# Rescheduling of normalisation row work, softmax-denominator sums and FFN weight fetches in the static job plan

A Trainium2 kernel in raw Bass, reviewed for correctness before it was run.

## The reference

~~~python
import numpy as np
import jax
import jax.numpy as jnp
def _softmax(x, axis=-1):
    return jax.nn.softmax(x, axis=axis)
def _gelu(x):
    return jax.nn.gelu(x, approximate=True)
def _silu(x):
    return jax.nn.silu(x)
def _sigmoid(x):
    return jax.nn.sigmoid(x)
def _layernorm(x, axis=-1, eps=1e-05):
    m = jnp.mean(x, axis=axis, keepdims=True)
    v = jnp.var(x, axis=axis, keepdims=True)
    return (x - m) / jnp.sqrt(v + eps)
def _scatter_add(tgt, idx, src, axis=0):
    return tgt.at[idx].add(src)
def _segment_sum(src, seg, n):
    return jax.ops.segment_sum(src, seg, n)
kernel_name = 'mk_sandwich_d1_jaxref_r4_4a7449'
def setup_inputs(seed: int=0):
    np.random.seed(seed)
    _w = jnp.asarray
    def _L0_attn_setup():
        import jax, jax.numpy as jnp
        import numpy as np
        import math
        HIDDEN = 512
        NUM_HEADS = 16
        HEAD_SIZE = HIDDEN // NUM_HEADS
        BATCH = 2
        SEQ = 512
        key = jax.random.key(seed)
        k_x, k_wq, k_bq, k_wo, k_bo = jax.random.split(key, 5)
        scale_in = 1.0 / math.sqrt(HIDDEN)
        return {'x': jax.random.normal(k_x, (BATCH, SEQ, HIDDEN), dtype=jnp.float32), 'Wqkv': jax.random.normal(k_wq, (HIDDEN, 3 * HIDDEN), dtype=jnp.float32) * scale_in, 'bqkv': jax.random.normal(k_bq, (3 * HIDDEN,), dtype=jnp.float32) * 0.01, 'Wo': jax.random.normal(k_wo, (HIDDEN, HIDDEN), dtype=jnp.float32) * scale_in, 'bo': jax.random.normal(k_bo, (HIDDEN,), dtype=jnp.float32) * 0.01}
    _L0_attn_in = _L0_attn_setup()
    def _L0_ffn_setup():
        import jax, jax.numpy as jnp
        import numpy as np
        ZERO_POINT = 128.0
        def _dequant(wq, scale):
            return (wq.astype(jnp.float32) - ZERO_POINT) * scale[:, None]
        key = jax.random.key(seed)
        ks = jax.random.split(key, 7)
        H, I = (512, 2048)
        B, S = (2, 512)
        hidden_state = jax.random.normal(ks[0], (B, S, H), dtype=jnp.float32)
        gate_w = jax.random.randint(ks[1], (I, H), 0, 64, dtype=jnp.int32)
        up_w = jax.random.randint(ks[2], (I, H), 0, 64, dtype=jnp.int32)
        down_w = jax.random.randint(ks[3], (H, I), 0, 64, dtype=jnp.int32)
        gate_scale = jax.random.uniform(ks[4], (I,), dtype=jnp.float32) * 0.02
        up_scale = jax.random.uniform(ks[5], (I,), dtype=jnp.float32) * 0.02
        down_scale = jax.random.uniform(ks[6], (H,), dtype=jnp.float32) * 0.02
        return {'hidden_state': hidden_state, 'gate_w': gate_w, 'gate_scale': gate_scale, 'up_w': up_w, 'up_scale': up_scale, 'down_w': down_w, 'down_scale': down_scale}
    _L0_ffn_in = _L0_ffn_setup()
    _d = {'L0_attn_x': _L0_attn_in['x'], 'L0_attn_Wqkv': _L0_attn_in['Wqkv'], 'L0_attn_bqkv': _L0_attn_in['bqkv'], 'L0_attn_Wo': _L0_attn_in['Wo'], 'L0_attn_bo': _L0_attn_in['bo'], 'L0_ffn_gate_w': _L0_ffn_in['gate_w'], 'L0_ffn_gate_scale': _L0_ffn_in['gate_scale'], 'L0_ffn_up_w': _L0_ffn_in['up_w'], 'L0_ffn_up_scale': _L0_ffn_in['up_scale'], 'L0_ffn_down_w': _L0_ffn_in['down_w'], 'L0_ffn_down_scale': _L0_ffn_in['down_scale']}
    _x0 = _d['L0_attn_x']
    _d['L0_attn_x'] = jax.random.normal(jax.random.fold_in(jax.random.key(seed), 1), (4, 1024, 512), dtype=_x0.dtype)
    del _x0
    return _d
def reference(L0_attn_x, L0_attn_Wqkv, L0_attn_bqkv, L0_attn_Wo, L0_attn_bo, L0_ffn_gate_w, L0_ffn_gate_scale, L0_ffn_up_w, L0_ffn_up_scale, L0_ffn_down_w, L0_ffn_down_scale):
    def _L0_attn_ref(x, Wqkv, bqkv, Wo, bo):
        import jax, jax.numpy as jnp
        import numpy as np
        import math
        HIDDEN = 512
        NUM_HEADS = 16
        HEAD_SIZE = HIDDEN // NUM_HEADS
        BATCH = 2
        SEQ = 512
        b, s, _ = x.shape
        kqv = x @ Wqkv + bqkv
        kqv = kqv.reshape(b, s, 3, NUM_HEADS, HEAD_SIZE)
        q = kqv[:, :, 0]
        k = kqv[:, :, 1]
        v = kqv[:, :, 2]
        scores = jnp.einsum('bsnh,btnh->bnst', k, q) / math.sqrt(HEAD_SIZE)
        ones = jnp.ones_like(scores)
        scores = jnp.triu(scores) + -10000.0 * jnp.tril(ones, k=-1)
        attn = jax.nn.softmax(scores, axis=2)
        out = jnp.einsum('bnkq,bknh->bqnh', attn, v)
        out = out.reshape(b, s, NUM_HEADS * HEAD_SIZE)
        return out @ Wo + bo
    def _L0_ffn_ref(hidden_state, gate_w, gate_scale, up_w, up_scale, down_w, down_scale):
        import jax, jax.numpy as jnp
        import numpy as np
        ZERO_POINT = 128.0
        def _dequant(wq, scale):
            return (wq.astype(jnp.float32) - ZERO_POINT) * scale[:, None]
        Wg = _dequant(gate_w, gate_scale)
        Wu = _dequant(up_w, up_scale)
        Wd = _dequant(down_w, down_scale)
        g = jnp.einsum('bsh,ih->bsi', hidden_state, Wg)
        u = jnp.einsum('bsh,ih->bsi', hidden_state, Wu)
        h = jax.nn.silu(g) * u
        return jnp.einsum('bsi,hi->bsh', h, Wd)
    x = L0_attn_x
    x = x + _layernorm(_L0_attn_ref(_layernorm(x, axis=-1), L0_attn_Wqkv, L0_attn_bqkv, L0_attn_Wo, L0_attn_bo), axis=-1)
    x = x + _layernorm(_L0_ffn_ref(_layernorm(x, axis=-1), L0_ffn_gate_w, L0_ffn_gate_scale, L0_ffn_up_w, L0_ffn_up_scale, L0_ffn_down_w, L0_ffn_down_scale), axis=-1)
    return x
_drawn_inputs = setup_inputs
def setup_inputs(seed=0):
    import zlib
    import numpy as np
    out = dict(_drawn_inputs(seed))
    spreads = {}
    factors = {}
    for name, (base, spread) in spreads.items():
        noise = np.random.default_rng([zlib.crc32(name.encode()), seed]).standard_normal(out[name].shape)
        drawn = base * np.exp(spread * noise) if base else spread * noise
        out[name] = jnp.asarray(drawn.astype(out[name].dtype))
    for name, factor in factors.items():
        out[name] = (out[name] * factor).astype(out[name].dtype)
    return out
~~~

## The kernel before

This version passed the check below.

Parts that the change does not touch are left out, as marked.

~~~python
from contextlib import ExitStack
import concourse.bass as bass
from concourse import mybir
from concourse.alu_op_type import AluOpType as ALU
F32 = mybir.dt.float32
F32R = mybir.dt.float32r
F16 = mybir.dt.float16
BF16 = mybir.dt.bfloat16
I32 = mybir.dt.int32
ACT = mybir.ActivationFunctionType
AX = mybir.AxisListType
B, S, D = 4, 1024, 512
NH, HD = 16, 32
I = 2048
EPS = 1e-5
NG = 4 * B
NT = B * S // 128
XS = 1024.0
T = 4096.0
MROW = 32768.0
HBOUND = (128.0 * D) ** 2
HMAX = 60000.0
TERMS = ((0, 0), (1, 0), (0, 1))
STEPS = [(j, kb) for j in range(2) for kb in range(4 * j + 3)]
NS = len(STEPS)
# ... lines 26 to 32 left out
FFN = [(4, c) for c in range(8)] + [(2 * m + half, c) for half in range(2) for m in range(2) for c in range(4)]
RAW = [1 if i < 8 else (i + 2) % 4 for i in range(len(FFN))]
RAW_NO = [RAW[:i + 1].count(RAW[i]) for i in range(len(FFN))]
RAW_BEFORE = [max([k for k in range(i) if RAW[k] == RAW[i]], default=None) for i in range(len(FFN))]
BY = ["act"] * 10 + ["pool"] * 10 + ["dve"] * 4
SUMS = NG - 2
def first_den(n, j):
    return 4 * j if n < SUMS else 0
def staged(kinds, items):
    n = len(kinds)
    return [[(kinds[s], items[i - s]) for s in reversed(range(n)) if 0 <= i - s < len(items)]
            for i in range(len(items) + n - 1)]
LOTS = [[(2, 0, 384, 0)], [(1, 0, 256, 0), (0, 0, 128, 256)], [(3, 0, 512, 0)], [(6, 512, 384, 0)],
        [(5, 512, 256, 0), (4, 512, 128, 256)], [(4, 0, 512, 0)], [(5, 0, 512, 0)], [(6, 0, 512, 0)],
        [(7, 0, 512, 0)], [(7, 512, 512, 0)]]
EARLY = 2
def pooled(n, s):
    return n % 4 == 2 and (s < 4 or s == NS - 1)
def diagonal(qb, k0, w):
    return k0 + w == (qb + 1) * 128
LN1 = ("ln1_stats", "ln1_norm", "ln1_turn")
LN2 = ("wo_stats", "wo_z", "residual", "norm2", "turn2")
DEV_FOR = {"ln1_norm": "ln1_stats", "wo_z": "wo_stats", "norm2": "residual"}
def with_dev(job):
    return [("dev", DEV_FOR[job[0]], job[1]), job] if job[0] in DEV_FOR else [job]
def projections(n):
    b, g = divmod(n, 4)
    out = {}
    if n + 2 < NG:
        for i, s in enumerate(((0, 2, 3, 7) if b else (1, 3, 7, 9), (0, 1, 2, 3), (1, 3, 7, 9), (1, 2, 3, 8))[g]):
            out[s] = ("qk", n + 2, i % 2, i // 2)
    if n == 0:
        for i, s in enumerate((0, 2, 5, 8)):
            out[s] = ("vproj", 4 + i)
    if b + 1 < B:
        first = 8 * b + 8 + (0, 0, 2, 7)[g]
        for i, s in enumerate(((), (7, 9), (0, 2, 4, 6, 8), (0,))[g]):
            out[s] = ("vproj", first + i)
    if g == 3:
        for i, s in enumerate((5, 7, 9)):
            out[s] = ("woproj", 8 * b + i)
    elif b > 0 and g < 2:
        for i, s in enumerate(((1, 5, 8, 9), (5,))[g]):
            out[s] = ("woproj", 8 * b - 8 + (3, 7)[g] + i)
    return out
def adding(step):
    return step < NS * SUMS and 5 <= step % NS <= 7
def row_work():
    room = {}
    for n in range(NG):
        for s, (j, kb) in enumerate(STEPS):
            room[NS * n + s] = 18 - (24 if s in (0, 3) else 10 if s == NS - EARLY else 0)
        for s, job in projections(n).items():
            room[NS * n + s] += 19 if job[0] == "qk" else 12
    cost = {"ln1_stats": 9, "ln1_turn": 7, "wo_stats": 9, "residual": 17, "turn2": 7}
    chains = []
    for n in range(NG):
        b, g = divmod(n, 4)
        chains += [(NS * n + s + 1, LN2, job[1]) for s, job in projections(n).items() if job[0] == "woproj"]
        if g == 1 and b + 1 < B:
            chains += [(NS * n + (0, 1, 2, 3, 4, 5, 6, 7)[k], LN1, 8 * b + 8 + k) for k in range(8)]
    at = {}
    untaken = 0
    def free(kind, step):
        return kind in ("ln1_turn", "turn2") and pooled(*divmod(step, NS))
    chains.sort(key=lambda c: (c[1] is LN2, c[0]))
    left = [[first, list(kinds), t] for first, kinds, t in chains]
    for step in range(NS * NG + 24):
        for chain in left:
            ready, kinds, t = chain
            if ready > step or not kinds:
                continue
            kind = kinds[0]
            if kind == "residual" and ("wo_stats", t - 2) in at and at.get(("turn2", t - 2), step) >= step:
                continue
            if kind == "residual" and adding(step):
                continue
            if kind == "ln1_stats" and t >= 10 and at.get(("ln1_norm", t - 2), step) + 2 > step:
                continue
            if kind in ("ln1_norm", "norm2") and untaken == 2 or kind in cost and not free(kind, step) and (
                    room.get(step, 99) < cost[kind]):
                continue
            untaken += {"ln1_norm": 1, "norm2": 1, "ln1_turn": -1, "turn2": -1}.get(kind, 0)
            if kind in cost and step in room and not free(kind, step):
                room[step] -= cost[kind]
            at[kind, t] = step
            chain[0] = step + 1
            kinds.pop(0)
    return at
def products_of(step, n, s):
    if step is None:
        return []
    summed = step[0] < SUMS and step[1] == 1 and step[2] < 4
    out = [] if summed else [("den",) + step]
    out.append(("num",) + step)
    if summed and step[2] > 0:
        out += [("sum",) + step + (h,) for h in (0, 2) if h == 0 or s != 7]
    return out + [("den", n, 1, 0)] * (s == NS - 1 and n < SUMS)
LAST = (124, 125, 126, 127)
def order_of_jobs():
    plan = []
    add = plan.append
    first = [[each for job in lot for each in with_dev(job)] for lot in staged(LN1, list(range(8)))]
    plan += [("load_xs", 0), ("load_xs", 1), ("load_w", 0), ("load_xs", 2), ("load_xs", 3), ("load_bias",)]
    plan += [("load_w", 1), ("load_w", 2), ("load_rows",), ("load_w", 3), ("ones_rows", 1)]
    for t in range(0, 4, 2):
        plan += [("ln1_stats", t), ("ln1_stats", t + 1), ("devs", t)]
    plan += [("ln1_norm", 0), ("ln1_norm", 1), ("ln1_stats", 4), ("ln1_stats", 5), ("devs", 4)]
    plan += [("ln1_turn", 0), ("ln1_norm", 2), ("ln1_turn", 1), ("ln1_norm", 3)]
    plan += [("ln1_stats", 6), ("ln1_stats", 7), ("devs", 6), ("square", 0)]
    plan += [("ln1_turn", 2), ("ln1_norm", 4), ("norms", 0), ("ln1_turn", 3), ("ln1_norm", 5), ("norm_max", 0), ("bias_max",)]
    plan += [("ln1_turn", 4), ("ln1_norm", 6), ("square", 1), ("ln1_turn", 5), ("ln1_norm", 7), ("norms", 1)]
    plan += [("ln1_turn", 6), ("norm_max", 1), ("ln1_turn", 7), ("inverses", 0), ("qk_scale", 0), ("split", 0)]
    plan += [("inverses", 1), ("qk_scale", 1), ("split", 1), ("square", 2), ("qk", 0, 0, 0), ("qk", 0, 1, 0)]
    plan += [("norms", 2), ("norm_max", 2), ("mjob", 0, 0), ("qk", 0, 0, 1), ("square", 3), ("mjob", 0, 1)]
    plan += [("qk", 0, 1, 1), ("inverses", 2), ("split", 2), ("mjob", 0, 2), ("ones_rows", 0), ("packs", 0)]
    fill = [("qk", 1, i % 2, i // 2) for i in range(4)] + [("vproj", t) for t in range(4)]
    for i in range(3, len(LOTS)):
        add(fill.pop(0))
        if i == 4:
            plan += [("norms", 3), ("norm_max", 3), ("load_scales",)]
        if i == 6:
            plan += [("inverses", 3), ("vo_scale",)]
        add(("mjob", 0, i))
    plan += [("mjoin", 0), ("mturn", 0)] + fill
    plan += [("packs", 1), ("load_x", 8), ("load_x", 9)] + [("mjob", 1, i) for i in range(EARLY)]
    rows = {}
    for job, step in row_work().items():
        rows.setdefault(step, []).append(job)
    pend = None
    for n in range(NG):
        b, g = divmod(n, 4)
        if n == NG - 4:
            plan += [("ffn_fetch", 0)]
        if g == 3:
            plan += [("load_xr", 8 * b), ("load_xr", 8 * b + 1)]
        if n == NG - 1:
            add(("load_x2", 0))
        ends = projections(n)
        for s, (j, kb) in enumerate(STEPS):
            here = rows.get(NS * n + s, [])
            add(("step", n, s))
            plan += [("dev", DEV_FOR[job[0]], job[1]) for job in here if job[0] in DEV_FOR]
            lot, of = (s + EARLY, n + 1) if s < NS - EARLY else (s + EARLY - NS, n + 2)
            if of < NG:
                add(("mjob", of, lot))
            plan += [job for job in here if job[0] in ("ln1_turn", "turn2")]
            if (s == 1 and n > 0) or s == 4:
                add(("halve", n if s == 4 else n - 1, 0 if s == 4 else 1))
            products = products_of(pend, n, s)
            if n < NG - 2:
                plan += products
            plan += [("score", n, j, kb, h) for h in range(4)]
            if n < NG - 2 and pend is not None and last(*pend[1:]):
                plan += [("invert",) + pend[:2], ("normalise",) + pend[:2]]
            if s == 7 and n < NG - 2:
                add(("sum",) + pend + (2,))
            if s == NS - EARLY and n + 1 < NG:
                plan += [("mjoin", n + 1), ("mturn", n + 1)]
            if n >= NG - 2:
                plan += products
                if last(*pend[1:]):
                    plan += [("invert",) + pend[:2], ("normalise",) + pend[:2]]
            plan += [job for job in here if job[0] not in ("ln1_turn", "turn2")]
            if n == 0 and s in (3, 4, 5, 6):
                add(("split_o", s - 3))
            if n == 0 and s in (7, 9):
                add(("ffn_scales", s // 8))
            if s in ends:
                add(ends[s])
            if n == NG - 3 and s == 4:
                plan += [("ffn_fetch", 8), ("ffn_fetch", 9)]
            if n == NG - 3 and s == NS - 2:
                plan += [("ffn_fetch", 10)]
            plan += [each for i in range(24) if ffn_step(i) == NS * n + s
                     for each in [("ffn_load", i)] + [("ffn_fetch", k) for k in range(24) if RAW_BEFORE[k] == i]]
            pend = (n, j, kb)
        if n + 2 < NG:
            add(("packs", n + 2))
    plan += [("den",) + pend, ("num",) + pend, ("invert",) + pend[:2], ("normalise",) + pend[:2], ("halve",) + pend[:2]]
    tail = [with_dev(job) for s in range(12) for job in rows.get(NS * NG + s, [])]
    started = max(job[1] for job in plan if job[0] == "woproj") + 1
    left = list(range(started, NT))
    for i in range(2 * len(left) + len(LN2) - 1):
        tail.append([each for k, t in enumerate(left) if 0 <= i - 2 * k <= len(LN2)
                     for each in with_dev(((("woproj",) + LN2)[i - 2 * k], t))])
    plan += [("load_x2", 1), ("load_x1", 0), ("load_x1", 1), ("load_ds",)]
    later = []
    for n in range(128):
        if 3 <= n < 3 + len(tail):
            plan += tail[n - 3]
        add(("gate_up", n))
        if 2 <= n < LAST[0] + 2:
            add(("down", n - 2))
            if (n - 2) % 16 == 15:
                for s in range(4):
                    add(("scale_out", (n - 2) // 16, s))
                    later.append(("finish", (n - 2) // 16, s))
        if later and n % 2:
            add(later.pop(0))
    assert not later
    plan += [("last_down", s, jobs) for s, jobs in ((0, LAST[:3]), (1, LAST[:3]), (0, LAST[3:]), (1, LAST[3:]), (2, LAST),
                                                    (3, LAST))]
    plan += [("scale_out", 7, s) for s in range(4)]
    plan += [("finish", 7, s) for s in range(4)]
    return plan
def ffn_step(i):
    return NS * (NG - 4) + 3 + 2 * i if i < 8 else NS * (NG - 2) - 2 + i - 8
PLAN = order_of_jobs()
def ordinals():
    seen, out = {}, {}
    for job in PLAN:
# ... lines 245 to 247 left out
NO, TOTAL = ordinals()
STAT, DEV, SHIFT = {}, {}, {}
for job in PLAN:
    if job[0] in ("ln1_stats", "wo_stats", "residual"):
        STAT[job] = len(STAT) + 1
    elif job[0] == "dev":
        DEV[job[1:]] = len(DEV) + 1
        SHIFT[job[1:]] = len(SHIFT) + 1
    elif job[0] == "devs":
        for t in (job[1], job[1] + 1):
            DEV["ln1_stats", t] = len(DEV) + 1
            SHIFT["ln1_stats", t] = len(SHIFT) + 1
    elif job[0] == "scale_out" and job[1] == 7 or job[0] == "finish" and job[1] < 7:
        STAT["finish", job[1], job[2]] = len(STAT) + 1
        DEV["finish", job[1], job[2]] = len(DEV) + 1
        if job[1] == 7:
            SHIFT["finish", job[1], job[2]] = len(SHIFT) + 1
STAT_JOB = {no: job for job, no in STAT.items()}
NORMED = {}
for job in PLAN:
    if job[0] in ("ln1_norm", "norm2"):
        NORMED[("ln1_turn" if job[0] == "ln1_norm" else "turn2", job[1])] = len(NORMED) + 1
USE = {no: job for job, no in NORMED.items()}
ON_POOL, now = {}, None
for job in PLAN:
    if job[0] == "step":
        now = job
    elif job[0] in ("ln1_turn", "turn2"):
        ON_POOL[job] = now is not None and pooled(*now[1:])
BANK, FORMER, held = {}, {}, {}
# ... lines 278 to 282 left out
for job in PLAN:
# ... lines 284 to 300 left out
    elif kind == "invert":
        held[7] = job
        if job[2] == 0 and job[1] < SUMS:
            RING.append(7)
        continue
    elif kind == "den":
        if job[3] == first_den(job[1], job[2]):
            FREE = [5]
# ... lines 309 to 324 left out
SMALL = {}
# ... lines 326 to 330 left out
WORK = {"ln1_stats": 9, "wo_stats": 9, "residual": 17, "ln1_turn": 7, "turn2": 7, "vproj": 8, "woproj": 8,
# ... lines 332 to 341 left out
LOT_NO = {job[1:]: NO[job] for job in PLAN if job[0] == "mjob"}
SUMMED = [i for i, (j, kb) in enumerate(STEPS) if j == 1 and kb < 4]
# ... lines 344 to 349 left out
STEP = {(n, j, kb): NS * n + i + 1 for n in range(NG) for i, (j, kb) in enumerate(STEPS)}
DIAG = {step: i + 1 for i, step in enumerate(step for step in STEP if step[2] >= 4 * step[1])}
# ... lines 352 to 362 left out
def build(nc, x, wqkv, bcols, bqkv, wo, bo, wg, wu, gs, us, wd, ds, out):
    ctx = ExitStack()
    with ctx:
# ... lines 366 to 378 left out
        ctx.enter_context(nc.sbuf_tensor("fence", [128, (end - base) // 4 - 32], F32))
        A = Map(base)
        a0 = A.at
        W = [A(f"w{p}", [128, 4, 1536], F16) for p in "hl"]
# ... lines 383 to 386 left out
        V = [V0, A("v1", [128, 8, 512], F32)]
# ... lines 388 to 394 left out
        WO = [A(f"wo{p}", [128, 4, 512], F16) for p in "hl"]
# ... lines 396 to 428 left out
        GU = Bm("gu", [128, 4, 2, I], F16)
# ... lines 430 to 432 left out
        WD = Map(a1 - 16384)("wd", [128, 16, 512], F16)
# ... lines 434 to 449 left out
        ps = ctx.enter_context(nc.psum_tensor("ps", [128, 8, 512], F32))
        NUM, DEN = ps[:, 6, :], ps[:, 7, :]
        x1d = nc.dram_tensor("x1d", (B * S, D), F32, kind="Internal").ap()
        x2d = nc.dram_tensor("x2d", (B * S, 1024), F16, kind="Internal").ap()
        xf = x.rearrange("b s d -> (b s) d")
        of = out.rearrange("b s d -> (b s) d")
        def sem(name):
            return ctx.enter_context(nc.semaphore(name))
# ... lines 458 to 496 left out
        def converted(e, jobs):
            for name in ("act", "pool", "dve"):
                if name in BY[:jobs]:
                    e.wait_ge(s_cv[name], BY[:jobs].count(name))
        def lower_half(no):
            return s_lo[(no - 1) % 2], (no - 9) // 2 + 1
        def lower_half_of_rows(e, engine, job):
            no = NORMED[job]
            k = (no - 1) % 2
            e.wait_ge(s_xh if job[0] == "ln1_turn" else s_x2h, NO[job])
            engine.tensor_tensor(xh[:, k, 1, :], xn[:, k, :], xh[:, k, 0, :], ALU.subtract).then_inc(s_lo[k], 1)
        def halves_sent(e, no):
# ... lines 509 to 526 left out
        SCALED = SMALL[("vo_scale",)]
        def raw_of_ffn(i):
            which, c = FFN[i]
            k = RAW[i]
# ... lines 531 to 536 left out
        def attention_over(e):
            e.wait_ge(s_sc, TOTAL["score"])
            e.wait_ge(s_ex, TOTAL["score"])
            e.wait_ge(s_dg, 2 * len(DIAG))
            e.wait_ge(s_num, TOTAL["num"])
        block = ctx.enter_context(nc.Block())
        @block.sync
        def _(sp):
            e = Engine(sp)
            wv = wqkv.rearrange("(c p) n -> p c n", p=128)
            def load_xr(t):
                e.wait_ge(s_wl, 16)
                if t >= 2:
                    e.wait_ge(d_o1[t % 2], 16 * (t // 2))
                    e.wait_ge(s_xn, NORMED["turn2", t - 2])
                sp.dma_start(xr[:, t % 2, :], xf[t * 128:(t + 1) * 128, :]).then_inc(d_xr[t % 2], 16)
            for job in PLAN:
# ... lines 554 to 558 left out
                elif kind == "load_x" or kind == "ln1_norm" and 8 <= a[0] < NT - 2:
                    t = a[0] if kind == "load_x" else a[0] + 2
                    if t >= 10:
                        e.wait_ge(s_xn, NORMED["ln1_turn", t - 2])
                    sp.dma_start(xin[:, t % 2, :], xf[t * 128:(t + 1) * 128, :]).then_inc(d_x[t % 2], 16)
                elif kind == "load_w":
                    m = a[0]
                    src = wv[:, :, m * 512:(m + 1) * 512] if m < 3 else wo.rearrange("(c p) n -> p c n", p=128)
                    sp.dma_start(rawof(m), src).then_inc(d_w[m], 16)
                elif kind == "load_bias":
                    sp.dma_start(braw[:], bqkv.partition_broadcast(128)).then_inc(d_bias, 16)
# ... lines 570 to 579 left out
                elif kind == "packs":
                    n = a[0]
                    i = n % 2
                    if n >= 2:
                        e.wait_ge(s_sc, NO["score", n - 2, 1, 6, 3])
                    for m, r, p in ((0, 0, 0), (0, 1, 0), (1, 0, 0), (1, 2, 0), (0, 2, 1), (1, 1, 1)):
                        e.wait_ge((s_qh, s_ql)[p], NO["qk", n, m, 1])
# ... lines 587 to 618 left out
                elif kind == "ffn_fetch":
                    i = a[0]
                    if i == 0:
                        e.wait_ge(s_xn, NORMED["ln1_turn", NT - 1])
                    if RAW[i] == 0:
                        e.wait_ge(d_p[0], packed(NG - 2))
                        e.wait_ge(s_mr, reduced(NG - 2, len(LOTS) - 1, 3))
                    if RAW[i] >= 2:
                        e.wait_ge(s_qk, TOTAL["qk"])
                        e.wait_ge(s_v, TOTAL["vproj"])
                    if RAW_BEFORE[i] is not None:
                        k = RAW_BEFORE[i]
                        e.wait_ge(s_cv[BY[k]], BY[:k + 1].count(BY[k]))
                    ra, src, _ = raw_of_ffn(i)
                    sp.dma_start(ra, src).then_inc(d_raw[RAW[i]], 16)
                elif kind == "load_x2" or kind == "gate_up" and a[0] % 16 == 15 and a[0] // 16 + 2 < 8:
                    Tt = a[0] if kind == "load_x2" else a[0] // 16 + 2
# ... lines 636 to 673 left out
        def _(pe):
# ... lines 675 to 685 left out
            for job in PLAN:
# ... lines 687 to 765 left out
                elif kind in ("den", "num"):
# ... lines 767 to 769 left out
                    if kind == "den":
# ... lines 771 to 773 left out
                        if kb < 4 * j and n < SUMS:
                            e.wait_ge(s_sum, NO["sum", n, 1, 3, 2])
                    elif kb == 0 and (n, j) != (0, 0):
                        e.wait_ge(s_at, 2 * n + j)
# ... lines 778 to 781 left out
                    for kb_, at, q0 in blocks(j, kb):
                        if kind == "num":
                            e.wait_ge(s_vw, NO["vproj", b * 8 + kb_])
                        for h in range(4):
                            e.wait_ge(s_ex, NO["score", n, j, kb, h])
                            rows = slice(32 * h, 32 * h + 32)
                            heads = ones[:] if kind == "den" else V[b % 2][:, kb_, g * 128 + 32 * h:g * 128 + 32 * h + 32]
                            mm = pe.matmul((DEN if kind == "den" else NUM)[rows, q0:512], heads,
                                           Pt[:, ks, h, at:at + 512 - q0],
                                           start=kb_ == (first_den(n, j) if kind == "den" else 0),
                                           stop=kb_ == 4 * j + 3)
                    mm.then_inc(s_den if kind == "den" else s_num, 1)
                elif kind == "gate_up":
                    n = a[0]
# ... lines 796 to 835 left out
        def _(act):
            e = Engine(act)
            def normalised(dst, src, job):
                m = (STAT[job] - 1) % 8
                e.wait_ge(s_nb, SHIFT[job])
                return act.activation(dst, src, ACT.Identity, scale=rs[:, m, 1:2], bias=rs[:, m, 2:3])
            def upper_half(no):
                k = (no - 1) % 2
                e.wait_ge(s_xn, no)
                if no > 10:
                    halves_sent(e, no - 2)
                return act.activation(xh[:, k, 0, :], xn[:, k, :], ACT.Copy)
            for job in PLAN:
                kind, a = job[0], job[1:]
                if kind == "square":
                    m = a[0]
                    e.wait_ge(d_w[m], 16)
                    act.activation(sq[:, :, m * 512:(m + 1) * 512], rawof(m), ACT.Square).then_inc(s_sq, 1)
                elif kind == "split_o":
                    c = a[0]
                    e.wait_ge(s_pn, pn(3, 2))
                    act.activation(WO[0][:, c, :], woraw[:, c, :], ACT.Copy, scale=N_(15, 16)).then_inc(s_wh, 1)
                elif kind == "split":
                    m = a[0]
                    e.wait_ge(s_pn, pn(m, 2))
                    for c in range(4):
                        act.activation(halves(m)[0][:, c, :], rawof(m)[:, c, :], ACT.Copy, scale=N_(12 + m, 13 + m)
                                       ).then_inc(s_wh, 1)
                elif kind in ("ln1_norm", "norm2"):
                    t = a[0]
                    no = NORMED["ln1_turn" if kind == "ln1_norm" else "turn2", t]
                    if 2 < no <= 10:
                        e.wait_ge(s_tr, NO[USE[no - 2]])
                    elif no > 10:
                        e.wait_ge(*lower_half(no - 2))
                    src, of_stats = (rows1(t), "ln1_stats") if kind == "ln1_norm" else (xr[:, t % 2, :], "residual")
                    normalised(xn[:, (no - 1) % 2, :], src, (of_stats, t)).then_inc(s_xn, 1)
                elif kind == "wo_z":
                    t = a[0]
                    normalised(yt[:, t % 2, :], yt[:, t % 2, :], ("wo_stats", t)).then_inc(s_z, 1)
                elif kind == "ln1_turn":
                    t = a[0]
                    if t < 8:
                        e.wait_ge(s_tr, NO[job])
                        act.activation(xT[:, t, 0, :, :], ps[:, BANK[job], :].rearrange("p (c n) -> p c n", c=4),
                                       ACT.Copy).then_inc(s_xh, 1)
                    else:
                        upper_half(NORMED[job]).then_inc(s_xh, 1)
                elif kind == "halve":
                    n, j = a
                    e.wait_ge(s_small, SCALED)
                    e.wait_ge(s_at, NO[job])
                    act.activation(rec[:], rec[:], ACT.Identity, bias=bvcol[:, n % 4:n % 4 + 1]).then_inc(s_ab, 1)
                elif kind == "turn2":
                    upper_half(NORMED[job]).then_inc(s_x2h, 1)
                elif kind == "qk":
# ... lines 892 to 896 left out
                    if n >= 2:
                        e.wait_ge(d_p[n % 2], packed(n - 2))
                        e.wait_ge(s_mx, reduced(n - 2, len(LOTS) - 1, 3))
                    e.wait_ge(s_qk, NO[job])
                    act.activation(stage[:, m, 0, j * 512:(j + 1) * 512], bk, ACT.Identity, scale=N_(32 + m, 33 + m),
                                   bias=abcol[:, 4 * m + g:4 * m + g + 1]).then_inc(s_qh, 1)
                    if NO[job] > 2:
                        e.wait_ge(s_ql, NO[job] - 2)
                    act.activation(tq[:, (NO[job] - 1) % 2, :], bk, ACT.Identity, scale=N_(32 + m, 33 + m),
                                   bias=abcol[:, 4 * m + g:4 * m + g + 1]).then_inc(s_tq, 1)
                elif kind == "vproj":
                    t = a[0]
                    b = t // 8
                    e.wait_ge(s_small, SCALED)
                    if b == 1:
                        e.wait_ge(s_us, 2)
                    if b >= 2:
                        e.wait_ge(s_num, STEP[4 * (b - 2) + 3, 1, 6])
                    e.wait_ge(s_v, NO[job])
                    act.activation(V[b % 2][:, t % 8, :], ps[:, BANK[job], :], ACT.Copy, scale=c_v).then_inc(s_vw, 1)
                elif kind == "score":
                    n, j, kb, h = a
                    step = STEP[a[:3]]
                    off = begin(j, kb)
                    e.wait_ge(s_small, SCALED)
                    if BEFORE[step] is not None:
                        before = divmod(BEFORE[step] - 1, NS)
                        e.wait_ge(s_num, BEFORE[step])
                        if before[0] >= SUMS:
                            pass
                        elif before[1] == SUMMED[0]:
                            e.wait_ge(s_den, NO["den", before[0], 1, 0])
                        elif before[1] in SUMMED:
                            e.wait_ge(s_sum, NO[("sum", before[0]) + STEPS[before[1]] + (h // 2 * 2,)])
                    e.wait_ge(s_sc, NO[job])
                    act.activation(Pt[:, PBUF[step], h, off:512], ps[:, BANK[job], off:512], ACT.Exp, scale=esc
                                   ).then_inc(s_ex, 1)
                elif kind == "ffn_load" and BY[a[0]] == "act":
                    i = a[0]
                    if FFN[i][0] == 4:
                        e.wait_ge(s_num, STEP[11, 1, 6])
                    else:
                        e.wait_ge(s_qk, TOTAL["qk"])
                        e.wait_ge(s_v, TOTAL["vproj"])
                    e.wait_ge(d_raw[RAW[i]], 16 * RAW_NO[i])
                    ra, _, dst = raw_of_ffn(i)
                    act.activation(dst, ra, ACT.Copy, bias=-128.0).then_inc(s_cv["act"], 1)
                elif kind == "gate_up":
                    n = a[0]
                    i = n % 16
                    e.wait_ge(s_us, 7)
                    if n == 0:
                        attention_over(e)
                    elif n >= 2:
                        e.wait_ge(s_hf, n - 1)
                    e.wait_ge(s_g, n + 1)
                    act.activation(sg[:, n % 2, :], ps[:, BANK["gate", n], :], ACT.Silu, scale=gsc[:, i:i + 1]
                                   ).then_inc(s_sg, 1)
                    if n >= 4:
                        e.wait_ge(s_dwn, down_value(n - 4))
                    e.wait_ge(s_hf, n + 1)
                    act.activation(hh[:, n % 4, :], hf[:, n % 2, :], ACT.Copy).then_inc(s_hh, 1)
                elif kind == "finish" and a[0] == 7:
                    s = a[1]
                    e.wait_ge(s_y, 4 * 7 + s + 1)
                    normalised(yy[:, s, :], yy[:, s, :], job).then_inc(s_z2, 1)
        @block.vector
        def _(dve):
            e = Engine(dve)
            def stats(src, job):
                no = STAT[job]
                if no > 3:
                    e.wait_ge(s_mv, no - 3)
                dve.bn_stats(st[:, (no - 1) % 3, :], src).then_inc(s_st, 1)
                e.wait_ge(s_st, no)
                if no > 8:
                    e.wait_ge(*used(no - 8))
                dve.bn_aggr(mv[:, (no - 1) % 8, :], st[:, (no - 1) % 3, :]).then_inc(s_mv, 1)
            def normalised(dst, src, job):
                m = (STAT[job] - 1) % 8
                e.wait_ge(s_rs, DEV[job])
                return dve.tensor_scalar(dst, src, mv[:, m, 0:1], rs[:, m, 1:2], ALU.subtract, ALU.mult)
            for job in PLAN:
                kind, a = job[0], job[1:]
                if kind == "ln1_stats":
# ... lines 982 to 986 left out
                    stats(rows1(t), job)
                elif kind == "ln1_turn" and a[0] < 8:
                    t = a[0]
                    e.wait_ge(s_xh, NO[job])
                    dve.tensor_tensor(xT[:, t, 1, :, :], ps[:, BANK[job], :].rearrange("p (c n) -> p c n", c=4),
                                      xT[:, t, 0, :, :], ALU.subtract).then_inc(s_xl, 1)
                elif kind in ("ln1_turn", "turn2") and not ON_POOL[job]:
                    lower_half_of_rows(e, dve, job)
                elif kind == "bias_max":
# ... lines 996 to 1074 left out
                elif kind == "mjoin":
                    n = a[0]
                    of_all = mcol[:, n % 2, 0:32].rearrange("p (h q) -> p h q", h=4)[:, :, 4:8]
                    e.wait_ge(s_mr, reduced(n, len(LOTS) - 1, 3))
                    dve.tensor_tensor(of_all, of_all, mcol[:, n % 2, 32:48].rearrange("p (h q) -> p h q", h=4), ALU.max
                                      ).then_inc(s_mj, 1)
# ... lines 1081 to 1090 left out
                elif kind == "invert":
                    n, j = a
                    e.wait_ge(s_den, NO["den", n, j, 4 * j + 2])
                    if NO[job] > 1:
                        e.wait_ge(s_al, NO[job] - 1)
# ... lines 1096 to 1106 left out
                elif kind == "woproj":
# ... lines 1108 to 1110 left out
                    if t >= 2:
                        e.wait_ge(s_x1, NO["residual", t - 2])
                    e.wait_ge(s_wo, NO[job])
                    dve.scalar_tensor_tensor(out=yt[:, t % 2, :], in0=ps[:, BANK[job], :], scalar=c_o, in1=bo_b[:],
                                             op0=ALU.mult, op1=ALU.add).then_inc(s_yt, 1)
                elif kind == "wo_stats":
                    t = a[0]
                    e.wait_ge(s_yt, NO["woproj", t])
                    stats(yt[:, t % 2, :], job)
                elif kind == "residual":
# ... lines 1121 to 1123 left out
                    e.wait_ge(s_z, NO["wo_z", t])
                    dve.tensor_tensor(xr[:, k, :], yt[:, k, :], xr[:, k, :], ALU.add).then_inc(s_x1, 1)
                    e.wait_ge(s_x1, NO[job])
                    stats(xr[:, k, :], job)
                elif kind == "ffn_load" and BY[a[0]] == "dve":
                    i = a[0]
                    e.wait_ge(s_qk, TOTAL["qk"])
                    e.wait_ge(s_v, TOTAL["vproj"])
                    e.wait_ge(d_raw[RAW[i]], 16 * RAW_NO[i])
                    ra, _, dst = raw_of_ffn(i)
                    dve.tensor_scalar(dst, ra, -128.0, 1.0, ALU.add, ALU.mult).then_inc(s_cv["dve"], 1)
                elif kind == "gate_up":
                    n = a[0]
# ... lines 1137 to 1161 left out
                elif kind == "finish":
# ... lines 1163 to 1168 left out
                    e.wait_ge(s_z2, NO[job])
                    dve.tensor_tensor(yy[:, s, :], yy[:, s, :], x1in[:, Tt % 2, s, :], ALU.add).then_inc(s_fo, 1)
        @block.gpsimd
        def _(pool):
# ... lines 1173 to 1194 left out
            def deviation(job, scale):
                no = DEV[job]
                m = (STAT[job] - 1) % 8
                e.wait_ge(s_mv, STAT[job])
                pool.tensor_scalar(rs[:, m, 0:1], mv[:, m, 1:2], EPS, scale ** -2, ALU.add, ALU.mult).then_inc(s_var, 1)
                e.wait_ge(s_const, 10)
                e.wait_ge(s_var, no)
                pool.tensor_tensor(rs[:, m, 1:2], rs[:, m, 0:1], half[:, 0:1], ALU.pow).then_inc(s_rs, 1)
            for job in PLAN:
# ... lines 1204 to 1240 left out
                elif kind == "norm_max":
# ... lines 1242 to 1253 left out
                    e.wait_ge(s_pn, pn(m, 3))
                    pool.tensor_tensor(N_(16 + m, 17 + m), N_(22 + m, 23 + m), N_(4 + m, 5 + m), ALU.add).then_inc(s_pn, 1)
                    e.wait_ge(s_pn, pn(m, 4))
                    pool.tensor_scalar(N_(25 + m, 26 + m), N_(16 + m, 17 + m), sc_, lo_, ALU.mult, ALU.max
# ... lines 1258 to 1274 left out
                elif kind == "sum":
                    n, j, kb, h = a
                    e.wait_ge(s_num, STEP[n, 1, 0])
                    e.wait_ge(s_ex, NO["score", n, j, kb, h + 1])
                    if kb > 1:
                        e.wait_ge(s_sum, NO["sum", n, j, kb - 1, h])
                    pool.tensor_tensor(Pt[:, 2, h:h + 2, :], Pt[:, 2, h:h + 2, :], Pt[:, PBUF[STEP[a[:3]]], h:h + 2, :],
                                       ALU.add).then_inc(s_sum, 1)
                elif kind == "halve":
                    n, j = a
# ... lines 1285 to 1291 left out
                elif kind == "ffn_load" and BY[a[0]] == "pool":
                    i = a[0]
                    e.wait_ge(s_qk, TOTAL["qk"])
                    e.wait_ge(s_v, TOTAL["vproj"])
                    e.wait_ge(d_raw[RAW[i]], 16 * RAW_NO[i])
                    ra, _, dst = raw_of_ffn(i)
                    pool.tensor_scalar(dst, ra, -128.0, 1.0, ALU.add, ALU.mult).then_inc(s_cv["pool"], 1)
                elif kind in ("ln1_turn", "turn2") and ON_POOL[job]:
                    lower_half_of_rows(e, pool, job)
def kernel(L0_attn_x, L0_attn_Wqkv, L0_attn_bqkv, L0_attn_Wo, L0_attn_bo, L0_ffn_gate_w, L0_ffn_gate_scale,
# ... lines 1302 to 1321 left out
    args = {k: nc.dram_tensor("in_" + k, a.shape, mybir.dt.from_np(a.dtype), kind="ExternalInput").ap()
            for k, a in arrays.items()}
    out = nc.dram_tensor("out_x", (B, S, D), F32, kind="ExternalOutput").ap()
# ... lines 1325 to 1328 left out
~~~

## The change

The change smooths the attention phase. Row transposes (`ln1_turn`, `turn2`) are kept out of the steps where Pool sums probability tiles, and the next batch's first layer norm starts one step earlier to make up for it. The last pair of sums moves behind the scores of step 7, the summed denominator matmul moves to step 0 of the next group, and some `dev` jobs move behind the scores. FFN weight fetches 1 to 7 are issued from the ScalarE queue, right after the conversion that frees their raw buffer, instead of from SP.

~~~diff
--- before.py
+++ after.py
@@ -89,9 +89,9 @@
     for n in range(NG):
         b, g = divmod(n, 4)
         chains += [(NS * n + s + 1, LN2, job[1]) for s, job in projections(n).items() if job[0] == "woproj"]
         if g == 1 and b + 1 < B:
-            chains += [(NS * n + (0, 1, 2, 3, 4, 5, 6, 7)[k], LN1, 8 * b + 8 + k) for k in range(8)]
+            chains += [(NS * n + (-1, 0, 1, 2, 3, 4, 5, 6)[k], LN1, 8 * b + 8 + k) for k in range(8)]
     at = {}
     untaken = 0
     def free(kind, step):
         return kind in ("ln1_turn", "turn2") and pooled(*divmod(step, NS))
@@ -104,9 +104,9 @@
                 continue
             kind = kinds[0]
             if kind == "residual" and ("wo_stats", t - 2) in at and at.get(("turn2", t - 2), step) >= step:
                 continue
-            if kind == "residual" and adding(step):
+            if kind in ("residual", "ln1_turn", "turn2") and adding(step):
                 continue
             if kind == "ln1_stats" and t >= 10 and at.get(("ln1_norm", t - 2), step) + 2 > step:
                 continue
             if kind in ("ln1_norm", "norm2") and untaken == 2 or kind in cost and not free(kind, step) and (
@@ -124,11 +124,11 @@
         return []
     summed = step[0] < SUMS and step[1] == 1 and step[2] < 4
     out = [] if summed else [("den",) + step]
     out.append(("num",) + step)
-    if summed and step[2] > 0:
-        out += [("sum",) + step + (h,) for h in (0, 2) if h == 0 or s != 7]
-    return out + [("den", n, 1, 0)] * (s == NS - 1 and n < SUMS)
+    if summed and step[2] in (1, 2):
+        out += [("sum",) + step + (h,) for h in (0, 2)]
+    return [("den",) + step[:2] + (0,)] * (s == 0 and step[0] < SUMS) + out
 LAST = (124, 125, 126, 127)
 def order_of_jobs():
     plan = []
     add = plan.append
@@ -171,9 +171,12 @@
         ends = projections(n)
         for s, (j, kb) in enumerate(STEPS):
             here = rows.get(NS * n + s, [])
             add(("step", n, s))
-            plan += [("dev", DEV_FOR[job[0]], job[1]) for job in here if job[0] in DEV_FOR]
+            plan += [("act_fetch", i) for i in range(1, 8) if ffn_step(i - 1) + 1 == NS * n + s]
+            devs = [("dev", DEV_FOR[job[0]], job[1]) for job in here if job[0] in DEV_FOR]
+            soon = 1 if s < 3 else len(devs)
+            plan += devs[:soon]
             lot, of = (s + EARLY, n + 1) if s < NS - EARLY else (s + EARLY - NS, n + 2)
             if of < NG:
                 add(("mjob", of, lot))
             plan += [job for job in here if job[0] in ("ln1_turn", "turn2")]
@@ -181,13 +184,13 @@
                 add(("halve", n if s == 4 else n - 1, 0 if s == 4 else 1))
             products = products_of(pend, n, s)
             if n < NG - 2:
                 plan += products
-            plan += [("score", n, j, kb, h) for h in range(4)]
+            plan += [("score", n, j, kb, h) for h in range(4)] + devs[soon:]
             if n < NG - 2 and pend is not None and last(*pend[1:]):
                 plan += [("invert",) + pend[:2], ("normalise",) + pend[:2]]
             if s == 7 and n < NG - 2:
-                add(("sum",) + pend + (2,))
+                plan += [("sum",) + pend + (h,) for h in (0, 2)]
             if s == NS - EARLY and n + 1 < NG:
                 plan += [("mjoin", n + 1), ("mturn", n + 1)]
             if n >= NG - 2:
                 plan += products
@@ -204,9 +207,9 @@
                 plan += [("ffn_fetch", 8), ("ffn_fetch", 9)]
             if n == NG - 3 and s == NS - 2:
                 plan += [("ffn_fetch", 10)]
             plan += [each for i in range(24) if ffn_step(i) == NS * n + s
-                     for each in [("ffn_load", i)] + [("ffn_fetch", k) for k in range(24) if RAW_BEFORE[k] == i]]
+                     for each in [("ffn_load", i)] + [("ffn_fetch", k) for k in range(8, 24) if RAW_BEFORE[k] == i]]
             pend = (n, j, kb)
         if n + 2 < NG:
             add(("packs", n + 2))
     plan += [("den",) + pend, ("num",) + pend, ("invert",) + pend[:2], ("normalise",) + pend[:2], ("halve",) + pend[:2]]
@@ -930,8 +933,13 @@
                             e.wait_ge(s_sum, NO[("sum", before[0]) + STEPS[before[1]] + (h // 2 * 2,)])
                     e.wait_ge(s_sc, NO[job])
                     act.activation(Pt[:, PBUF[step], h, off:512], ps[:, BANK[job], off:512], ACT.Exp, scale=esc
                                    ).then_inc(s_ex, 1)
+                elif kind == "act_fetch":
+                    i = a[0]
+                    e.wait_ge(s_cv["act"], i)
+                    ra, src, _ = raw_of_ffn(i)
+                    act.dma_start(ra, src).then_inc(d_raw[RAW[i]], 16)
                 elif kind == "ffn_load" and BY[a[0]] == "act":
                     i = a[0]
                     if FFN[i][0] == 4:
                         e.wait_ge(s_num, STEP[11, 1, 6])
~~~

## The check

The check is the build for the chip, then a run in the instruction-level simulator with its race detector on. The run must end, and the outputs must be finite and agree with the reference within bounds. The ways it can end:

A. it passes
B. a data race: two accesses to the same memory (SBUF, PSUM or DRAM) that nothing orders, a PSUM bank conflict among them
C. a semaphore race: a wait that different increments can meet, or an increment or clear that is not ordered with a wait and can change what the wait sees
D. deadlock or hang: instructions wait on each other for ever, whether the build finds the cycle, the simulator stops, or the run times out
E. NaN or inf turns up in an output or on the way
F. wrong values: finite, but they differ from the reference by more than the check allows
G. a read of memory that was never written or still holds another tile's data, or an access out of bounds
H. the build refuses the kernel: no space, an operand or instruction that the hardware rules do not allow, or a check of the builder such as low-precision accumulation
I. the chip stops the program with an error

## The review, before the run

Every engine walks the same `PLAN` in order. A wait is therefore safe when the job it names stands earlier in `PLAN`. A wait on a later job of the same engine can never be met.

**Raw FFN buffer, `d_raw[1]`: safe.** `act_fetch` i runs one step after `ffn_load` i-1 and waits `s_cv["act"]` >= i, which is that conversion's own increment. Each `ffn_load` has already waited for `16 * RAW_NO[i]`, so the SP and ACT increments are ordered. Fetch 11 on SP still waits for conversion 7. `range(8, 24)` drops exactly fetches 1 to 7, and steps 124 to 136 all fall inside the loop. A plain DMA from ACT is legal HWDGE, by the Trainium skill's "DMA: Bandwidth & Descriptors".

**Denominator in bank 7: looks safe.** The order stays `den` (n,1,4), (n,1,5), (n,1,0), (n,1,6). Start remains on kb 4 and stop on the last block, and `invert` waits for (n,1,6). The wait on `NO["sum", n, 1, 3, 2]` names a job from step 7. At n = 14 the products follow the scores. That would matter only if probability buffer 2 is reused in step 0, and the buffer map is not shown.

**Sums: safe.** There are still six per group in the same order, and `n < NG - 2` matches `SUMS`.

**Dev jobs: safe.** Their order among themselves within a step is unchanged, `DEV` and `SHIFT` are recomputed, and each still precedes its consumer.

**LN1 for the second batch: safe.** Simulating `row_work` gives turns 8 to 15 at steps 11, 12, 14, 18, 19, 19, 21, 23. The first qk jobs that need each four of them are at 21 and 27, and the vproj jobs are also later than their turns.

**LN2 rows against `yt`: least trust.** `yt[:, t % 2, :]` is written by DVE in `woproj`, which waits `e.wait_ge(s_x1, NO["residual", t - 2])`. Only DVE's own `residual` jobs increment `s_x1`. So `residual` t-2 must precede `woproj` t in `PLAN`. The `woproj` positions are fixed in `projections`: for n = 4, tiles 3, 4, 5, 6 stand at steps 41, 45, 48, 49. The residual positions come from `row_work`.

Rooms for steps 40 to 49 are 13, 30, 37, 13, 18, 30, 18, 37, 20, 30. Up to step 45 both versions agree:
- Tile 0: residual 38, turn2 40.
- Tile 1: residual 41, turn2 43.
- Tile 2: residual 44 (17 of 18), norm2 45.
- Tile 3: wo_stats 42, wo_z 43. Its residual finds room 6 short-circuited by its own readiness at 43, room 1 at step 44, and is barred by `adding` at 45 to 47.

Before the change, `turn2` 2 goes at step 46. Step 48 then has its whole room of 20, and `residual` 3 (cost 17) fits there. Row jobs are emitted before `add(ends[s])`, so it precedes `woproj` 5 at the end of step 48. `residual` 4 likewise lands at 49, just ahead of `woproj` 6. The old plan was exactly tight.

After the change, `turn2` 2 is barred at 46 and 47 by `kind in ("residual", "ln1_turn", "turn2") and adding(step)`. It goes at step 48, ahead of tile 3 in chain order, and takes 7 of 20. That leaves 13 < 17, so `residual` 3 slips to step 49.

`woproj` 5 still stands at step 48. DVE reaches it with `s_x1` = 3 and waits for `NO["residual", 3]` = 4. The increment belongs to an instruction behind it in the same DVE stream, so it can never come.

`woproj` 6 at 49 has the same fault, since `residual` 4 slips to 51. Starting LN1 one step earlier does not help; it takes 9 of step 49's room. Nothing in `order_of_jobs` moves `woproj` or checks the order. DVE stops, and the engines that depend on it follow.

Nothing visible fails earlier: no key is missing, and the new kind is ignored by the other engines' chains.

A 3%, B 2%, C 1%, D 91%, E 0.3%, F 1%, G 0.7%, H 0.8%, I 0.2%.

Forecast: D.

## The result

The version deadlocked.

~~~text
DeadlockException: Deadlock detected!
simulate(): machine quiescent with 55 timeline(s) still parked — deadlock:
  core 0 I-12034: parked on SemWait { wait: SyncWait { sync_type: semaphore, id: 176, ant_name: Some("s_sc"), wait_mode: sem_ge_imm, wait_value: Some(198), wait_reg: None }, receive_overhead_ns: 8 }
  core 0 I-12036: parked on DeviceAcquire { device: Engine { engine: Activation, component: WAIT_STAGE }, role: OTHER, parts: DeviceParts { mask: 65535, mode: 0 } }
  core 0 I-12038: parked on DeviceAcquire { device: Engine { engine: Activation, component: WAIT_STAGE }, role: OTHER, parts: DeviceParts { mask: 65535, mode: 0 } }
  core 0 I-12040: parked on DeviceAcquire { device: Engine { engine: Activation, component: WAIT_STAGE }, role: OTHER, parts: DeviceParts { mask: 65535, mode: 0 } }
  core 0 I-15277: parked on SemWait { wait: SyncWait { sync_type: semaphore, id: 193, ant_name: Some("s_x1"), wait_mode: sem_ge_imm, wait_value: Some(4), wait_reg: None }, receive_overhead_ns: 11 }
  core 0 I-18740: parked on SemWait { wait: SyncWait { sync_type: semaphore, id: 177, ant_name: Some("s_ex"), wait_mode: sem_ge_imm, wait_value: Some(198), wait_reg: None }, receive_overhead_ns: 35 }
  core 0 I-18742: parked on DeviceAcquire { device: Engine { engine: Pool, component: WAIT_STAGE }, role: OTHER, parts: DeviceParts { mask: 65535, mode: 0 } }
  core 0 I-18744: parked on DeviceAcquire { device: Engine { engine: Pool, component: WAIT_STAGE }, role: OTHER, parts: DeviceParts { mask: 65535, mode: 0 } }
  core 0 I-18746: parked on DeviceAcquire { device: Engine { engine: Pool, component: WAIT_STAGE }, role: OTHER, parts: DeviceParts { mask: 65535, mode: 0 } }
  core 0 I-18748: parked on DeviceAcquire { device: Engine { engine: Pool, component: WAIT_STAGE }, role: OTHER, parts: DeviceParts { mask: 65535, mode: 0 } }
  core 0 I-18750: parked on DeviceAcquire { device: Engine { engine: Pool, component: WAIT_STAGE }, role: OTHER, parts: DeviceParts { mask: 65535, mode: 0 } }
  core 0 I-18752: parked on DeviceAcquire { device: Engine { engine: Pool, component: WAIT_STAGE }, role: OTHER, parts: DeviceParts { mask: 65535, mode: 0 } }
  core 0 I-18754: parked on DeviceAcquire { device: Engine { engine: Pool, component: WAIT_STAGE }, role: OTHER, parts: DeviceParts { mask: 65535, mode: 0 } }
  core 0 I-18756: parked on DeviceAcquire { device: Engine { engine: Pool, component: WAIT_STAGE }, role: OTHER, parts: DeviceParts { mask: 65535, mode: 0 } }
  core 0 I-18764: parked on DeviceAcquire { de
~~~

## The repair

A later version passed the same check. Against the failing version:

~~~diff
--- before.py
+++ after.py
@@ -84,41 +84,46 @@
             room[NS * n + s] = 18 - (24 if s in (0, 3) else 10 if s == NS - EARLY else 0)
         for s, job in projections(n).items():
             room[NS * n + s] += 19 if job[0] == "qk" else 12
     cost = {"ln1_stats": 9, "ln1_turn": 7, "wo_stats": 9, "residual": 17, "turn2": 7}
     chains = []
     for n in range(NG):
         b, g = divmod(n, 4)
         chains += [(NS * n + s + 1, LN2, job[1]) for s, job in projections(n).items() if job[0] == "woproj"]
         if g == 1 and b + 1 < B:
-            chains += [(NS * n + (-1, 0, 1, 2, 3, 4, 5, 6)[k], LN1, 8 * b + 8 + k) for k in range(8)]
+            chains += [(NS * n + (0, 1, 2, 3, 4, 5, 6, 7)[k], LN1, 8 * b + 8 + k) for k in range(8)]
     at = {}
-    untaken = 0
+    untaken = []
     def free(kind, step):
         return kind in ("ln1_turn", "turn2") and pooled(*divmod(step, NS))
     chains.sort(key=lambda c: (c[1] is LN2, c[0]))
     left = [[first, list(kinds), t] for first, kinds, t in chains]
     for step in range(NS * NG + 24):
         for chain in left:
             ready, kinds, t = chain
             if ready > step or not kinds:
                 continue
             kind = kinds[0]
             if kind == "residual" and ("wo_stats", t - 2) in at and at.get(("turn2", t - 2), step) >= step:
                 continue
-            if kind in ("residual", "ln1_turn", "turn2") and adding(step):
+            if adding(step) and (kind == "residual" or step // NS % 4 == 1 and kind in ("ln1_turn", "turn2")):
                 continue
             if kind == "ln1_stats" and t >= 10 and at.get(("ln1_norm", t - 2), step) + 2 > step:
                 continue
-            if kind in ("ln1_norm", "norm2") and untaken == 2 or kind in cost and not free(kind, step) and (
-                    room.get(step, 99) < cost[kind]):
+            if kind in ("ln1_norm", "norm2") and len(untaken) == 2 or (
+                    kind in ("ln1_turn", "turn2") and untaken[0] != t):
                 continue
-            untaken += {"ln1_norm": 1, "norm2": 1, "ln1_turn": -1, "turn2": -1}.get(kind, 0)
+            if kind in cost and not free(kind, step) and room.get(step, 99) < cost[kind]:
+                continue
+            if kind in ("ln1_norm", "norm2"):
+                untaken.append(t)
+            if kind in ("ln1_turn", "turn2"):
+                untaken.pop(0)
             if kind in cost and step in room and not free(kind, step):
                 room[step] -= cost[kind]
             at[kind, t] = step
             chain[0] = step + 1
             kinds.pop(0)
     return at
 def products_of(step, n, s):
     if step is None:
         return []
~~~

## Which parts matter

Each of these was run through the same check:

- only the part of the repair at lines 108 to 108 (from `if kind in ("residual", "ln1_turn", "turn2") and adding(step):`) of the failing version: deadlocked, as before
- the repair without its part at lines 108 to 108 (from `if kind in ("residual", "ln1_turn", "turn2") and adding(step):`) of the failing version: deadlocked, as before

## Why

**The fault.** `row_work` decides in which step each row job stands, while `projections` fixes the steps of `woproj`. `row_work` starts the rows of tile t after `woproj` t, but nothing puts `residual` t-2 before `woproj` t. The DVE stream needs that: `woproj` t executes `e.wait_ge(s_x1, NO["residual", t - 2])`. In the code shown, `s_x1` is incremented only by DVE's own `residual` branch. So `residual` t-2 must stand before `woproj` t in `PLAN`.

The causing line is `if kind in ("residual", "ln1_turn", "turn2") and adding(step):`, which newly bars `turn2` at s = 5 to 7.

**The count.** With NS = 10, group n = 4 covers steps 40 to 49, and `woproj` 3, 4, 5, 6 stand at 41, 45, 48, 49.
- Tile 2: `residual` at 44, `norm2` at 45. Its `turn2` was at 46 before. It is now barred at 46 and 47 and goes at 48.
- Step 48 has room 20. `turn2` takes 7 and leaves 13, so `residual` 3 (cost 17) slips to 49. Before the change it had step 48 to itself.

**Code order.** In the DVE stream the waiter, `woproj` 5, stands at the end of step 48. The holder, `residual` 3, stands later, in step 49. `residual` 3 is the fourth residual, so the wait is for 4. DVE waits for an instruction behind it in its own stream.

The tool prints exactly this: `s_x1` with `wait_value: Some(4)`. Four scores are planned per step, so the ScalarE wait on `s_sc` for 198 = 4 * 49 + 2 is the second score of step 49. Pool's wait on `s_ex` for 198 lies one link further on. Both awaited values belong to a score of step 49, just after `woproj` 5 in plan order, which fits consequences of that stop. How PE came to stop is not shown, since its code is left out and the printout is cut.

**The repair.** The new line 108 bars `turn2` and `ln1_turn` only where `step // NS % 4 == 1`. Group 4 is not such a group, so `turn2` 2 returns to 46 and `residual` 3 to 48. The repair without this part still deadlocked, so the line is necessary.

The line alone also deadlocked, so it is not sufficient. A hand count (message not shown) points to the `-1, 0, 1, ...` starts:
- Layer-norm chains sort ahead of the LN2 chains. Starting at step 49, they take room there and in steps 50 to 54.
- `wo_stats` 5 slips from 49 to 51, and `wo_z` 5 follows at 52.
- `residual` 5 then finds room 4 at step 53 and 11 at 54, against a cost of 17, and is barred at 55.
- `woproj` 7 stands at 55 and needs `residual` 5: the same cycle again.

With starts at 0 to 7, `residual` 5 fits at 52.

The `untaken` list makes turns follow the order of the norms. The slot is chosen by parity, `(no - 1) % 2`, so a bare count could admit a norm whose slot is still occupied. By the hand count it does not change this wait. Whether the pass needs it was not run.

The repair cures the cycle by changing the order; it silences no check. It still asserts no link between `residual` and `woproj`. The moved sums, the `den` move, the `dev` split and `act_fetch` stay unchanged in the passing version, so they are not the fault.

## On a chip

The fault would hang a chip too: a VectorE wait is placed before the only instruction that can satisfy it, in the same in-order stream. This rests on the code and on the Trainium skill, whose page "Debugging Trainium Hangs" names unsatisfiable semaphore waits as a cause of kernel hangs; no chip run is shown.

## The review in hindsight

The review was right, and it named the exact wait. The deciding step was to treat `e.wait_ge(s_x1, NO["residual", t - 2])` as a constraint on `PLAN` order and then to run `row_work` step by step: "That leaves 13 < 17, so `residual` 3 slips to step 49." Its predicted value, `NO["residual", 3]` = 4, is the value in the tool message.

One gap, though not an error: its remark on the earlier layer-norm start, "Starting LN1 one step earlier does not help; it takes 9 of step 49's room.", is true but was not counted further. The partial runs show that narrowing the `adding` bar alone still deadlocks. Carrying the count on to `woproj` 7 at step 55 with the bar lifted would have shown that, by hand count, this start breaks the same rule for `residual` 5 on its own.

A smaller one is the unclear sentence about "room 6 short-circuited by its own readiness at 43"; tile 3's `residual` becomes ready at step 44, after `wo_z` at 43.

## What to carry to other kernels

When a planner emits the instruction streams, list every wait whose increment comes from the same engine and check that the producing job stands earlier in the plan. After any change to a readiness rule, a start step or a cost, recount the steps around jobs whose positions are fixed, because a 7-unit job moved by two steps was enough here to push out a 17-unit one. When one cause is found, lift it and count on: mending one line here left a deadlock.
